# A change to a kernel

A Trainium2 kernel in raw Bass. Each change is traced through the code before it is run; then its result is given, and at the end why.

## The inputs

The reference program's inputs, by name, type and shape:

~~~text
L0_attn_x: float32 [1, 2048, 512]
L0_attn_W_DQ: float32 [128, 512]
L0_attn_W_UQ: float32 [2048, 128]
L0_attn_W_QR: float32 [1024, 128]
L0_attn_W_DKV: float32 [128, 512]
L0_attn_W_UK: float32 [2048, 128]
L0_attn_W_UV: float32 [2048, 128]
L0_attn_W_KR: float32 [64, 512]
L0_attn_W_O: float32 [512, 2048]
L0_ffn_weight: float32 [512, 512]
L0_ffn_lora_A: float32 [8, 16, 512]
L0_ffn_lora_B: float32 [8, 512, 16]
L0_ffn_router_w: float32 [8, 512]
~~~

## The kernel

This version passes the check below. Parts that the changes do not touch are left out, as marked.

~~~python
from contextlib import ExitStack
import concourse.bass as bass
from concourse import mybir
from concourse.alu_op_type import AluOpType as ALU
ACT = mybir.ActivationFunctionType
AX = mybir.AxisListType
F32 = mybir.dt.float32
F32R = mybir.dt.float32r
P = 128
SEQ = 2048
DIM = 512
KC = DIM // P
TILES = SEQ // P
HEADS = 16
LAT = 128
ROT = 64
HALF = ROT // 2
EXPERTS, RANK = 8, 16
# ... lines 19 to 21 left out
QK_SCALE = (P + ROT) ** -0.5
# ... lines 23 to 27 left out
GT = GROUP * P
# ... lines 29 to 35 left out
SMALL = C_Q - C_A
COUPLES = TILES // 2
CT = 2 * P
UNITS = 2 * COUPLES
UHEADS = HEADS // 2
HQ = UHEADS * CT
HW = HQ // 2
HH = UHEADS // 2
SK = 4 * P
SV = 2 * P
def since(eng, sem, count):
    if not isinstance(count, int) or count > 0:
# ... lines 48 to 78 stand in the diff
        def sb(name, shape, dt=F32):
            return ctx.enter_context(nc.sbuf_tensor(name, shape, dt))
        def ps(name, shape):
            return ctx.enter_context(nc.psum_tensor(name, shape, F32))
        def sem(name):
            return ctx.enter_context(nc.semaphore(name))
# ... lines 85 to 105 left out
        prod = [[w_stage[:, 2 * n + m // 2, (m % 2) * 512:(m % 2 + 1) * 512] for m in range(4)] for n in range(2)]
        rot_f = [x_all[:, 8 + 2 * n:10 + 2 * n, :] for n in range(2)]
        rot_hl = [x_all[:, 4 * n:4 * n + 4, :].bitcast(F32R).rearrange("p (w e) n -> p w e n", w=2) for n in range(2)]
# ... lines 109 to 138 left out
        turned = sem("turned")
# ... lines 140 to 165 left out
        block = ctx.enter_context(nc.Block())
# ... lines 167 to 218 left out
        def _(pool):
            nc.gpsimd.memset(ident[:, :], 0.0).then_inc(cleared, 1)
            nc.gpsimd.memset(keep.causal[:, :], P_MAX).then_inc(cleared, 1)
            nc.gpsimd.memset(eps[:, :], EPS).then_inc(constants, 1)
            for e in range(EXPERTS):
                nc.gpsimd.memset(order[:, e:e + 1], float(EXPERTS - e)).then_inc(constants, 1)
            for t in (keep.cos, keep.sin, raw(keep.cq_h[:, :]), raw(keep.cq_l[:, :])):
                nc.gpsimd.memset(t[:, SEQ:SEQ + CT], 0.0).then_inc(constants, 1)
            pool.wait_ge(cleared, 2)
            nc.gpsimd.affine_select(out=ident[:, :], in_=ident[:, :], compare_op=ALU.not_equal, fill=1.0,
                                    base=0, pattern=[[-1, P]], channel_multiplier=1).then_inc(constants, 1)
            nc.gpsimd.affine_select(out=keep.causal[:, :], in_=keep.causal[:, :], compare_op=ALU.is_ge, fill=0.0,
                                    base=0, pattern=[[1, CT]], channel_multiplier=-1).then_inc(constants, 1)
            nc.gpsimd.memset(keep.ones[:, :], 1.0).then_inc(constants, 1)
# ... lines 233 to 549 left out
FULL, CORNER, LATE = range(3)
class Unit:
    def __init__(self, couple, par, added):
        self.couple, self.par = couple, par
# ... lines 554 to 556 left out
        self.has_next = not (last and par == 1)
        self.has_second = not last
        self.next_couple = couple + par
def sweep(eng, pair):
    def two(t, unit, k, prev):
        pair(t, unit, k, 0, FULL, prev)
        pair(t + 1, unit, k + 1, 1, FULL, FULL)
    def units(m, before, added, prev):
        for par in range(2):
            unit = Unit(m, par, added + par * (4 * m + 2))
            t = before + par * (2 * m + 2)
            pair(t, unit, 2 * m, 0, CORNER, prev)
            pair(t + 1, unit, 2 * m + 1, 1, LATE, CORNER)
            prev = LATE
# ... lines 571 to 579 stand in the diff
    eng.reg_mov(done, 12)
    eng.reg_mov(adds, 16)
    with eng.Fori(2, COUPLES - 1) as m:
        units(m, eng.snap(done, min_val=12, max_val=PAIRS), eng.snap(adds, min_val=16, max_val=2 * PAIRS), FULL)
        eng.reg_add(done, done, 4 * m + 4)
        eng.reg_add(adds, adds, 8 * m + 4)
    before = PAIRS - 4 * COUPLES
    units(COUPLES - 1, before, 2 * before - 2 * (UNITS - 2), FULL)
# ... lines 588 to 594 stand in the diff
            return ctx.enter_context(nc.sbuf_tensor(name, shape, dt))
        def sem(name):
# ... lines 597 to 617 stand in the diff
        exp_done = sem("exp_done")
        clipped = sem("clipped")
        high_done = sem("high_done")
        begun = sem("begun")
        summed = sem("summed")
        split = sem("split")
        weighed = sem("weighed")
        out_read = sem("out_read")
# ... lines 626 to 632 left out
        passed = sem("passed")
        scattered = sem("scattered")
        first_scattered = sem("first_scattered")
        summed_up = sem("summed_up")
        sums_read = sem("sums_read")
# ... lines 638 to 648 stand in the diff
                eng.dma_start(raw(rot_hh[par][rows:rows + ROT, :]).rearrange("r (q n) -> r q n", q=4),
                               mine[:, 0, :, :].rearrange("a (q f) (e n) -> (f e) (a q) n", q=4, e=2)).then_inc(signal, 16)
            for c in range(2):
# ... lines 652 to 654 left out
        def _(sp):
            loads_before = sp.alloc_register("loads_before")
            def pair(t, unit, k, slot, kind, prev):
                loaded = 16 * t
                if not isinstance(t, int):
                    sp.reg_mov(loads_before, loaded)
                    loaded = sp.snap(loads_before, min_val=0, max_val=16 * PAIRS)
                since(sp, scored, 2 * (t - 1))
                since(sp, keys_in, loaded)
                sp.dma_start(raw(key_slot[slot][:, :]), one_of(keys, k)).then_inc(keys_in, 16)
# ... lines 665 to 675 stand in the diff
                for c in range(2):
                    rest = slice((1 - c) * ROT, (2 - c) * ROT)
                    nc.gpsimd.memset(chunks(raw(rot_l0[n][rest, :]))[:, :, c, :], 0.0).then_inc(zeroed, 1)
            def store(n):
                pool.wait_ge(out_read, 2 * n + 2)
                pool.dma_start(one_of(heads_out, n), head_rows[:, :]).then_inc(heads_stored, 16)
                pool.wait_ge(sums_read, n + 1)
                pool.dma_start(one_of(sums_out, n).rearrange("(q g) t -> q (g t)", g=2),
                               sums[0:P:32, :]).then_inc(sums_stored, 16)
            queries = pool.alloc_register("queries")
            pool.reg_mov(queries, 3)
            def during(n, par, first=False, has_next=True, has_second=True):
                if has_next:
                    since(pool, passed, 16 * n)
                    pool.wait_ge(q_scored, queries)
                    pool.reg_add(queries, queries, 2)
                    gather(pool, n + 1, 1 - par, scattered)
                if not first:
                    store(n - 1)
                if has_second:
                    pool.wait_ge(r_step, 4 * n + 4)
                    pool.dma_start(turned[bass.ds(n + 2, 1), :, :, :].rearrange("a w p n -> p (a w) n"),
                                   raw(rot_hl[:, :, :, :]).rearrange("p w e n -> p w (e n)")).then_inc(passed, 16)
            during(0, 0, first=True)
            during(1, 1)
# ... lines 701 to 716 stand in the diff
                tokens = bass.ds(couple * CT, CT)
                for h in range(HH):
                    head = heads * UHEADS + half * HH + h
# ... lines 720 to 722 left out
                    mm = pe.matmul(out, keep.absorb_l[:, w], keep.cq_h[:, tokens], start=False, stop=True)
                mm.then_inc(q_scored, 1)
            def rotary(couple, heads):
                tokens = bass.ds(couple * CT, CT)
                for n in range(4):
# ... lines 728 to 731 left out
                    mm = pe.matmul(out, keep.qr_l[:, w], keep.cq_h[:, tokens], start=False, stop=True)
                mm.then_inc(r_scored, 1)
            def sum_up(par, bank):
                for q in range(4):
                    mm = pe.matmul(bank[q * 32:(q + 1) * 32, :], keep.ones[:, :],
                                   total[par][:, q * 512:(q + 1) * 512], start=True, stop=True)
                mm.then_inc(summed_up, 1)
# ... lines 739 to 761 left out
            ROWS = (slice(0, ROT), slice(ROT, P))
# ... lines 763 to 816 left out
            def pair(t, unit, k, slot, kind, prev):
# ... lines 818 to 827 left out
                if kind == CORNER:
                    pe.wait_ge(q_split, 2 * n + 2)
                    pe.wait_ge(first_scattered, 16 * SPREADS)
# ... lines 831 to 836 stand in the diff
                    pe.wait_ge(values_in, 16 * t)
# ... lines 838 to 843 stand in the diff
                    if prev == CORNER:
                        since(pe, out_read, 2 * n)
                    weigh(t - 1, 1, 1 - slot, prev, kind == CORNER, n if prev == CORNER and unit.has_second else None)
                if kind == CORNER:
                    if prev is not None:
                        pe.wait_ge(summed, unit.added)
                        pe.wait_ge(out_read, 2 * n - 1)
                        sum_up(1 - par, out_ps[:, 0, :])
                    if unit.has_next:
# ... lines 853 to 858 stand in the diff
                    if unit.has_second:
                        since(pe, out_read, 2 * n)
                        rotary(unit.couple + 1, par)
# ... lines 862 to 874 stand in the diff
                act.wait_ge(q_scored, 2 * unit + half + 1)
                nc.scalar.copy(q_h[par][:, half * HW:(half + 1) * HW], score_ps[:, half, :]).then_inc(q_high, 1)
            def read_out(unit, half):
                if half == 0:
                    since(act, heads_stored, 16 * unit)
                nc.scalar.copy(head_rows[:, half * HW:(half + 1) * HW],
                               out_ps[:, 2 * half:2 * half + 2, :]).then_inc(out_read, 1)
            def read_sums(n, bank):
                act.wait_ge(summed_up, n + 1)
                since(act, sums_stored, 16 * n)
                nc.scalar.copy(sums[:, :], bank[:, 0:512]).then_inc(sums_read, 1)
            def pair(t, unit, k, slot, kind, prev):
                n, par = unit.n, unit.par
                width = HW // 2 if kind == LATE else HW
                def exponential(half):
# ... lines 890 to 895 left out
                    if kind == CORNER and prev is not None:
                        act.wait_ge(summed, unit.added + half - 1)
                    nc.scalar.activation(prob[half][:, 0:width], score_ps[:, half, 0:width], ACT.Exp,
                                         scale=QK_SCALE).then_inc(exp_done, 1)
                def high(half):
                    act.wait_ge(clipped, 2 * t + half + 1)
                    since(act, weighed, 2 * t + half - 1)
                    nc.scalar.copy(prob_h[half][:, 0:width], prob[half][:, 0:width]).then_inc(high_done, 1)
                def begin(half):
                    since(act, summed_up, n - 1)
                    act.wait_ge(clipped, 2 * t + half + 1)
                    nc.scalar.copy(total[par][:, half * HW:(half + 1) * HW], prob[half][:, :]).then_inc(begun, 1)
                if kind != CORNER:
# ... lines 909 to 914 stand in the diff
                    act.wait_ge(weighed, 2 * t - 1)
                    read_out(n - 1, 0)
# ... lines 917 to 920 left out
                if prev is not None:
                    read_sums(n - 1, out_ps[:, 0, :])
                    act.wait_ge(weighed, 2 * t)
                    read_out(n - 1, 1)
# ... lines 925 to 939 stand in the diff
                dve.wait_ge(q_high, 2 * unit + half + 1)
                cols = slice(half * HW, (half + 1) * HW)
                nc.vector.tensor_tensor(q_l[par][:, cols], score_ps[:, half, :], q_h[par][:, cols],
                                        ALU.subtract).then_inc(q_split, 1)
            def turn(n, couple):
                dve.wait_ge(r_scored, n + 1)
                tokens = bass.ds(couple * CT, CT)
                cos, sin = (w[:, tokens].unsqueeze(1).to_broadcast([P, 2, CT]) for w in (keep.cos, keep.sin))
                even, odd = (out_ps[:, 2 + eo, :].rearrange("p (g t) -> p g t", g=2) for eo in range(2))
                for out, rows, angle in zip(prod, (even, even, odd, odd), (cos, sin, sin, cos)):
                    nc.vector.tensor_tensor(out[:, :].rearrange("p (g t) -> p g t", g=2), rows, angle,
                                            ALU.mult).then_inc(r_read, 1)
# ... lines 952 to 985 left out
            def pair(t, unit, k, slot, kind, prev):
# ... lines 987 to 990 left out
                if prev == FULL:
                    dve.wait_ge(summed, unit.added - 2 if kind == CORNER else unit.added + 2 * k)
# ... lines 993 to 998 left out
                if kind == FULL:
                    dve.wait_ge(summed, unit.added + 2 * k + 1)
                if kind != CORNER:
                    add(t, par, 0, kind)
                low(t, 1, kind)
                if kind == CORNER:
# ... lines 1005 to 1010 stand in the diff
                    if kind == LATE and isinstance(unit.couple, int) and unit.couple == 0:
                        add_turned(n)
                        split_turned(n)
                    if kind == FULL and prev == LATE:
# ... lines 1015 to 1200 stand in the diff
                finish(2 * n, 0, n)
# ... lines 1202 to 1219 stand in the diff
            gates(TILES - 1, 1)
            finish(TILES - 2, 0, COUPLES - 1)
            finish(TILES - 1, 1, COUPLES - 1)
def program(nc, x, w_all, w_uq, w_uk, w_qr, lora_b, w_uv, w_o, cos, sin, out):
    keys = nc.dram_tensor("keys", [TILES, P, SK], F32, kind="Internal").ap()
    values = nc.dram_tensor("values", [TILES, P, SV], F32, kind="Internal").ap()
    linear = nc.dram_tensor("linear", [TILES, P, DIM], F32, kind="Internal").ap()
    heads_rows = nc.dram_tensor("heads_rows", [UNITS, P, HQ], F32, kind="Internal").ap()
    sums = nc.dram_tensor("sums_rows", [UNITS, UHEADS, CT], F32, kind="Internal").ap()
    inverses = nc.dram_tensor("inverses", [UNITS, UHEADS, CT], F32, kind="Internal").ap()
    turned = nc.dram_tensor("turned", [UNITS, 2, P, 1024], F32, kind="Internal").ap()
    with ExitStack() as ctx:
        with ExitStack() as first_phases:
# ... lines 1233 to 1240 stand in the diff
    x = L0_attn_x.reshape(SEQ, DIM)
    kr_even, kr_odd = L0_attn_W_KR[0::2], L0_attn_W_KR[1::2]
    w_all = np.concatenate([L0_ffn_weight, L0_ffn_lora_A.reshape(ER, DIM), L0_ffn_router_w, L0_attn_W_DKV,
# ... lines 1244 to 1256 left out
def kernel(**inputs):
# ... lines 1258 to 1262 left out
    args = [nc.dram_tensor(n, a.shape, mybir.dt.from_np(a.dtype), kind="ExternalInput").ap() for n, a in arrays.items()]
    args.append(nc.dram_tensor("out", (SEQ, DIM), F32, kind="ExternalOutput").ap())
    program(nc, *args)
    result = run_bass_kernel_spmd(nc, [arrays], core_ids=[0])
    return result.results[0]["out"].reshape(1, SEQ, DIM)
~~~

## The check

Each version is built for the chip and then run in the instruction-level simulator with its race detector on. The run must end, and the outputs must be finite and agree with the reference within bounds. A version can fail by a data race, a semaphore race, a deadlock, NaN or inf, wrong values, a read of memory that it has not written, or a refusal by the build. The simulator fills memory that was never written with NaN and refuses most reads of bytes that still belong to an earlier tile.

## Change 1, to the kernel above

~~~diff
--- before.py
+++ after.py
@@ -48,31 +48,37 @@
         eng.wait_ge(sem, count)
 def raw(ap):
     return ap.bitcast(F32)
+WO_FIRST = 13
+def homes(nc, ctx, side, words, sets):
+    made = []
+    for tensors in sets:
+        with ExitStack() as lent:
+            made.append([lent.enter_context(nc.sbuf_tensor(name, [P, width], dt, side=side)) for name, width, dt in tensors])
+    ctx.enter_context(nc.sbuf_tensor("home_of_" + sets[0][0][0], [P, words], F32, side=side))
+    return made
 class Persistent:
     def __init__(self, nc, ctx):
         def sb(name, shape, dt):
             return ctx.enter_context(nc.sbuf_tensor(name, shape, dt))
-        self.cos = sb("cos", [P, SEQ + CT], F32)
-        self.sin = sb("sin", [P, SEQ + CT], F32)
-        self.absorb_h = sb("absorb_h", [P, HQ], F32R)
-        self.absorb_l = sb("absorb_l", [P, HQ], F32R)
-        self.qr_h = sb("qr_h", [P, 2 * GT], F32R)
-        self.qr_l = sb("qr_l", [P, 2 * GT], F32R)
-        self.cq_h = sb("cq_h", [P, SEQ + CT], F32R)
-        self.cq_l = sb("cq_l", [P, SEQ + CT], F32R)
+        ((self.cos, self.sin, self.qr_h, self.qr_l), (self.wo_first,),
+         (self.rows_h, self.rows_l, self.scale, self.x_in)) = homes(nc, ctx, "left", 2 * (SEQ + CT) + 4 * GT, (
+            (("cos", SEQ + CT, F32), ("sin", SEQ + CT, F32), ("qr_h", 2 * GT, F32R), ("qr_l", 2 * GT, F32R)),
+            (("wo_first", WO_FIRST * DIM, F32),),
+            (("rows_h0", HQ, F32R), ("rows_l0", HQ, F32R), ("scale0", HQ, F32), ("x_in0", DIM, F32))))
+        ((self.absorb_h, self.absorb_l, self.cq_h, self.cq_l),
+         (self.merged_h, self.x_in1)) = homes(nc, ctx, "left", 2 * HQ + 2 * (SEQ + CT), (
+            (("absorb_h", HQ, F32R), ("absorb_l", HQ, F32R), ("cq_h", SEQ + CT, F32R), ("cq_l", SEQ + CT, F32R)),
+            (("merged_h", HEADS * DIM, F32R), ("x_in1", DIM, F32))))
         self.causal = sb("causal", [P, CT], F32)
         self.ones = sb("ones", [P, 32], F32)
 class Top:
     def __init__(self, nc, ctx):
         self.head_rows = ctx.enter_context(nc.sbuf_tensor("head_rows", [P, HQ], F32, side="right"))
         self.sums = ctx.enter_context(nc.sbuf_tensor("sums", [P, 512], F32, side="right"))
-        with ExitStack() as lent:
-            self.q_h, self.q_l, self.rot_hh, self.rot_l0 = (
-                lent.enter_context(nc.sbuf_tensor(name, [P, HQ], F32R, side="right"))
-                for name in ("q_h0", "q_l0", "rot_hh0", "rot_l0"))
-            self.total = lent.enter_context(nc.sbuf_tensor("total0", [P, HQ], F32, side="right"))
-        self.wo = ctx.enter_context(nc.sbuf_tensor("wo", [P, HEADS, DIM], F32, side="right"))
-        self.uv = ctx.enter_context(nc.sbuf_tensor("uv", [P, HEADS, LAT], F32, side="right"))
+        (self.q_h, self.q_l, self.rot_hh, self.rot_l0), (self.merged_l,) = homes(nc, ctx, "right", 4 * HQ, (
+            (("q_h0", HQ, F32R), ("q_l0", HQ, F32R), ("rot_hh0", HQ, F32R), ("rot_l00", HQ, F32R)),
+            (("merged_l", HEADS * DIM, F32R),)))
+        (self.total,), (self.rows,) = homes(nc, ctx, "right", HQ, ((("total0", HQ, F32),), (("rows0", HQ, F32),)))
 def prepare(nc, keep, x, w_all, w_uq, w_uk, w_qr, lora_b, cos, sin, keys, values, linear, turned_out):
     ctx = ExitStack()
     with ctx:
@@ -571,9 +577,12 @@
             if not (isinstance(m, int) and m == 0):
                 two(t + 2, unit, 0, LATE)
                 prev = FULL
+                closing = isinstance(m, int) and m == COUPLES - 1
                 if not (isinstance(m, int) and m == 1):
-                    with eng.Fori(1, m) as n:
+                    with eng.Fori(1, m - 1 if closing else m) as n:
                         two(t + 2 + 2 * n, unit, 2 * n, FULL)
+                if closing:
+                    two(t + 2 * m, unit, 2 * m - 2, FULL)
     units(0, 0, 0, None)
     units(1, 4, 4, LATE)
     done, adds = eng.alloc_register("pairs_done"), eng.alloc_register("adds_done")
@@ -588,7 +597,7 @@
 PAIRS = 2 * COUPLES * (COUPLES + 1)
 EARLY = UNITS - 2
 SPREADS = 4
-def attend(nc, keep, top, keys, values, turned, w_uv, w_o, heads_out, sums_out, inverses):
+def attend_and_combine(nc, keep, top, keys, values, turned, w_uv, w_o, heads_out, sums_out, inverses, x, linear, out):
     ctx = ExitStack()
     with ctx:
         def sb(name, shape, dt=F32):
@@ -597,21 +606,38 @@
             return ctx.enter_context(nc.semaphore(name))
         key_slot = [sb(f"key_slot{n}", [P, SK], F32R) for n in range(2)]
         value_slot = [sb(f"value_slot{n}", [P, SV], F32R) for n in range(2)]
-        q_h = [top.q_h, sb("q_h1", [P, HQ], F32R)]
-        q_l = [top.q_l, sb("q_l1", [P, HQ], F32R)]
-        rot_hh = [top.rot_hh, sb("rot_hh1", [P, HQ], F32R)]
-        rot_l0 = [top.rot_l0, sb("rot_l01", [P, HQ], F32R)]
+        (q_h1, q_l1, rot_hh1, rot_l01), (rows_h1, rows_l1, lin_in1, gate1, late_sums) = homes(nc, ctx, "left", 4 * HQ, (
+            (("q_h1", HQ, F32R), ("q_l1", HQ, F32R), ("rot_hh1", HQ, F32R), ("rot_l01", HQ, F32R)),
+            (("rows_h1", HQ, F32R), ("rows_l1", HQ, F32R), ("lin_in1", DIM, F32), ("gate1", DIM, F32), ("late_sums", CT, F32))))
+        q_h, q_l, rot_hh, rot_l0 = [top.q_h, q_h1], [top.q_l, q_l1], [top.rot_hh, rot_hh1], [top.rot_l0, rot_l01]
         prob = [sb(f"prob{n}", [P, HW]) for n in range(2)]
         prob_h = [sb(f"prob_h{n}", [P, HW], F32R) for n in range(2)]
         prob_l = [sb(f"prob_l{n}", [P, HW], F32R) for n in range(2)]
         total = [top.total, sb("total1", [P, HQ])]
         head_rows, sums = top.head_rows, top.sums
-        prod = [sb(f"prod{n}", [P, 512]) for n in range(4)]
-        rot_f = sb("rot_f", [P, 2, 512])
-        rot_hl = sb("rot_hl", [P, 2, 2, 512], F32R)
+        (*prod, rot_f, rot_hl), (wo_rest, uv_flat), (rows1, scale1, lin_in0, gate0) = homes(nc, ctx, "left", 10 * 512, (
+            (*((f"prod{n}", 512, F32) for n in range(4)), ("rot_f", 2 * 512, F32), ("rot_hl", 4 * 512, F32R)),
+            (("wo_rest", (HEADS - WO_FIRST) * DIM, F32), ("uv", HEADS * LAT, F32)),
+            (("rows1", HQ, F32), ("scale1", HQ, F32), ("lin_in0", DIM, F32), ("gate0", DIM, F32))))
+        rot_f = rot_f[:, :].rearrange("p (e n) -> p e n", e=2)
+        rot_hl = rot_hl[:, :].rearrange("p (w e n) -> p w e n", w=2, e=2)
         early_sums = sb("early_sums", [EARLY * UHEADS, CT])
         score_ps = ctx.enter_context(nc.psum_tensor("score_ps", [P, 2, HW], F32))
         out_ps = ctx.enter_context(nc.psum_tensor("out_ps", [P, 4, 512], F32))
+        def by_heads(ap, width):
+            return ap.rearrange("p (h n) -> p h n", n=width)
+        wo_parts = [by_heads(keep.wo_first[:, :], DIM), by_heads(wo_rest[:, :], DIM)]
+        wo = [wo_parts[h // WO_FIRST][:, h % WO_FIRST, :] for h in range(HEADS)]
+        uv = by_heads(uv_flat[:, :], LAT)
+        merged_h, merged_l = by_heads(keep.merged_h[:, :], DIM), by_heads(top.merged_l[:, :], DIM)
+        rows, scale, rows_h, rows_l = ([by_heads(ap[:, :], P) for ap in pair] for pair in (
+            (top.rows, rows1), (keep.scale, scale1), (keep.rows_h, rows_h1), (keep.rows_l, rows_l1)))
+        x_in, lin_in, gate = ([ap[:, :] for ap in pair] for pair in (
+            (keep.x_in, keep.x_in1), (lin_in0, lin_in1), (gate0, gate1)))
+        late_sums = late_sums[0:(UNITS - EARLY) * UHEADS, :]
+        result = [sb(f"result{n}", [P, DIM]) for n in range(2)]
+        merge_ps = [score_ps[:, b // 2, (b % 2) * DIM:(b % 2 + 1) * DIM] for b in range(4)]
+        sum_ps = [score_ps[:, par, 0:DIM] for par in range(2)]
         zeroed = sem("zeroed")
         keys_in, values_in = sem("keys_in"), sem("values_in")
         scored = sem("scored")
@@ -638,11 +664,33 @@
         weights_in = sem("weights_in")
         early_in, inverted, inverses_out = sem("early_in"), sem("inverted"), sem("inverses_out")
         heads_stored, sums_stored = sem("heads_stored"), sem("sums_stored")
+        last_stored = sem("last_stored")
+        late_in, late_out = sem("late_in"), sem("late_out")
+        merged = sem("merged")
+        merge_high = sem("merge_high")
+        merge_split = sem("merge_split")
+        rows_in = [sem(f"rows_in{n}") for n in range(2)]
+        scale_in = [sem(f"scale_in{n}") for n in range(2)]
+        scale_spread = [sem(f"scale_spread{n}") for n in range(2)]
+        gate_in = [sem(f"gate_in{n}") for n in range(2)]
+        scaled = sem("scaled")
+        rows_high = sem("rows_high")
+        rows_split = sem("rows_split")
+        sigmoid = sem("sigmoid")
+        gated = sem("gated")
+        projected = [sem(f"projected{n}") for n in range(2)]
+        times = [sem(f"times{n}") for n in range(2)]
+        finished = sem("finished")
+        stored = [sem(f"stored{n}") for n in range(2)]
         block = ctx.enter_context(nc.Block())
         def one_of(ap, n):
             return ap[bass.ds(n, 1), :, :].rearrange("a p n -> (a p) n")
         def chunks(ap):
             return ap.rearrange("r (h c n) -> r h c n", h=2, c=2)
+        x_tiles = x.rearrange("(t p) n -> t p n", p=P)
+        out_tiles = out.rearrange("(t p) n -> t p n", p=P)
+        def closes(unit, kind, k, before):
+            return not unit.has_next and kind == FULL and isinstance(k, int) and k == 2 * unit.couple - before
         def gather(eng, n, par, signal):
             mine = turned[bass.ds(n, 1), :, :, :]
             for rows in (0, ROT):
@@ -665,11 +713,67 @@
                 since(sp, weighed, 2 * (t - 1))
                 since(sp, values_in, loaded)
                 sp.dma_start(raw(value_slot[slot][:, :]), one_of(values, k)).then_inc(values_in, 16)
+                if not unit.has_next and kind == FULL and isinstance(k, int) and k == 1:
+                    sp.wait_ge(merge_split, HEADS)
+                    sp.wait_ge(summed_up, UNITS - 1)
+                    sp.wait_ge(heads_stored, 16 * (UNITS - 2))
+                    sp.wait_ge(inverses_out, 16)
+                    for par in range(2):
+                        load_rows(par, par)
+                        load_scale(par, par)
+                    load_rest(0, 0)
+            def load_rows(t, par):
+                since(sp, rows_split, 2 * (t - 1))
+                tokens = slice(par * P, (par + 1) * P)
+                for half in range(2):
+                    unit, heads = bass.ds(t - par + half, 1), slice(half * UHEADS, (half + 1) * UHEADS)
+                    sp.dma_start(rows[par][:, heads, :], heads_out[unit, :, :].rearrange(
+                        "a p (h t) -> (a p) h t", t=CT)[:, :, tokens]).then_inc(rows_in[par], 16)
+            def load_scale(t, par):
+                sp.dma_start(scale[par][0:1, :, :], inverses[bass.ds(t - par, 2), :, par * P:(par + 1) * P].rearrange(
+                    "u h t -> (u h) t").unsqueeze(0)).then_inc(scale_in[par], 16)
+            def load_rest(t, par):
+                since(sp, finished, t - 1)
+                sp.dma_start(x_in[par], one_of(x_tiles, t)).then_inc(gate_in[par], 16)
+                sp.dma_start(lin_in[par], one_of(linear, t)).then_inc(gate_in[par], 16)
+            def store(t, par):
+                sp.wait_ge(finished, t + 1)
+                sp.dma_start(one_of(out_tiles, t), result[par][:, :]).then_inc(stored[par], 16)
+            def tile(t, par):
+                load_rows(t + 2, par)
+                load_scale(t + 2, par)
+                load_rest(t + 2, par)
+                store(t, par)
             sweep(sp, pair)
+            load_rows(2, 0)
+            load_scale(2, 0)
+            sp.wait_ge(scored, 2 * PAIRS)
+            load_rest(1, 1)
+            load_rows(3, 1)
+            load_scale(3, 1)
+            sp.wait_ge(out_read, 2 * UNITS)
+            sp.dma_start(one_of(heads_out, UNITS - 1), head_rows[:, :]).then_inc(last_stored, 16)
+            sp.wait_ge(sums_read, UNITS)
+            sp.dma_start(sums_out[UNITS - 1].rearrange("(q g) t -> q (g t)", g=2), sums[0:P:32, :]).then_inc(last_stored, 16)
+            sp.wait_ge(sums_stored, 16 * (UNITS - 1))
             sp.wait_ge(heads_stored, 16 * (UNITS - 1))
-            sp.wait_ge(sums_stored, 16 * (UNITS - 1))
-            sp.wait_ge(weights_in, 32)
-            sp.wait_ge(inverses_out, 16)
+            sp.wait_ge(last_stored, 32)
+            sp.dma_start(late_sums, sums_out[EARLY:UNITS].rearrange("u h t -> (u h) t")).then_inc(late_in, 16)
+            for par in range(2):
+                load_rest(2 + par, par)
+                store(par, par)
+            sp.wait_ge(inverted, 2)
+            sp.dma_start(inverses[EARLY:UNITS].rearrange("u h t -> (u h) t"), late_sums).then_inc(late_out, 16)
+            with sp.Fori(1, COUPLES - 2) as n:
+                for par in range(2):
+                    tile(2 * n + par, par)
+            sp.wait_ge(late_out, 16)
+            for par in range(2):
+                tile(TILES - 4 + par, par)
+            for par in range(2):
+                store(TILES - 2 + par, par)
+            for par in range(2):
+                sp.wait_ge(stored[par], 16 * COUPLES)
         @block.gpsimd
         def _(pool):
             for n in range(2):
@@ -701,16 +805,41 @@
             with pool.Fori(1, COUPLES - 1) as m:
                 for par in range(2):
                     during(2 * m + par, par)
+            pool.wait_ge(passed, 16 * (UNITS - 2))
+            pool.dma_start(wo_parts[0], w_o[:, 0:WO_FIRST, :]).then_inc(weights_in, 16)
+            pool.dma_start(wo_parts[1], w_o[:, WO_FIRST:HEADS, :]).then_inc(weights_in, 16)
+            pool.dma_start(uv, w_uv.rearrange("p (h l) -> p h l", h=HEADS)).then_inc(weights_in, 16)
             during(UNITS - 2, 0, has_second=False)
             pool.wait_ge(sums_stored, 16 * EARLY)
             pool.dma_start(early_sums[:, :], sums_out[0:EARLY].rearrange("u h t -> (u h) t")).then_inc(early_in, 16)
-            pool.wait_ge(scored, 2 * (PAIRS - 2 * COUPLES) + 1)
-            pool.dma_start(top.wo[:, :, :], w_o).then_inc(weights_in, 16)
             during(UNITS - 1, 1, has_next=False, has_second=False)
-            pool.wait_ge(summed_up, UNITS - 1)
-            pool.dma_start(top.uv[:, :, :], w_uv.rearrange("p (h l) -> p h l", h=HEADS)).then_inc(weights_in, 16)
             pool.wait_ge(inverted, 1)
             pool.dma_start(inverses[0:EARLY].rearrange("u h t -> (u h) t"), early_sums[:, :]).then_inc(inverses_out, 16)
+            def spread(par):
+                nc.gpsimd.partition_broadcast(scale[par], scale[par][0:1, :, :], channels=P).then_inc(scale_spread[par], 1)
+            pool.wait_ge(scale_in[0], 16)
+            spread(0)
+            pool.wait_ge(rows_in[0], 32)
+            pool.wait_ge(scale_spread[0], 1)
+            for half in range(2):
+                heads = slice(half * UHEADS, (half + 1) * UHEADS)
+                nc.gpsimd.tensor_tensor(rows[0][:, heads, :], rows[0][:, heads, :], scale[0][:, heads, :],
+                                        ALU.mult).then_inc(scaled, 1)
+            pool.wait_ge(scale_in[1], 16)
+            spread(1)
+            for half in range(2):
+                heads = slice(half * UHEADS, (half + 1) * UHEADS)
+                pool.wait_ge(rows_high, half + 1)
+                nc.gpsimd.tensor_tensor(rows_l[0][:, heads, :], rows[0][:, heads, :], rows_h[0][:, heads, :],
+                                        ALU.subtract).then_inc(rows_split, 1)
+            loaded = [pool.alloc_register(f"loaded{n}") for n in range(2)]
+            for register in loaded:
+                pool.reg_mov(register, 32)
+            with pool.Fori(1, COUPLES):
+                for par in range(2):
+                    pool.wait_ge(scale_in[par], loaded[par])
+                    pool.reg_add(loaded[par], loaded[par], 16)
+                    spread(par)
         @block.tensor
         def _(pe):
             def latent(couple, heads, half):
@@ -831,6 +960,8 @@
                     since(pe, scattered, 16 * SPREADS * n)
                 if kind == LATE and unit.has_next:
                     pe.wait_ge(q_split, 2 * n + 3)
+                if kind == LATE and not unit.has_next:
+                    pe.wait_ge(merge_split, HEADS - 2)
                 since(pe, exp_done, 2 * t - 1)
                 scores(0, par, slot, kind)
                 if prev in (LATE, FULL):
@@ -838,6 +969,8 @@
                     weigh(t - 1, 0, 1 - slot, prev, kind == CORNER)
                 if kind == LATE and unit.has_next:
                     pe.wait_ge(q_split, 2 * n + 4)
+                if kind == LATE and not unit.has_next:
+                    pe.wait_ge(merge_split, HEADS)
                 since(pe, exp_done, 2 * t)
                 scores(1, par, slot, kind)
                 if prev is not None:
@@ -853,6 +986,13 @@
                         for half in range(2):
                             pe.wait_ge(exp_done, 2 * t + 1 + half)
                             latent(unit.next_couple, 1 - par, half)
+                    else:
+                        pe.wait_ge(weights_in, 48)
+                        for h in range(HEADS):
+                            if h % 2 == 0 and h < 4:
+                                pe.wait_ge(exp_done, 2 * t + 1 + h // 2)
+                            since(pe, merge_split, h - 3)
+                            pe.matmul(merge_ps[h % 4], uv[:, h, :], wo[h], start=True, stop=True).then_inc(merged, 1)
                     pe.wait_ge(values_in, 16 * (t + 1))
                     since(pe, sums_read, n)
                     weigh(t, 0, slot, CORNER, False)
@@ -862,13 +1002,29 @@
             latent(0, 0, 0)
             latent(0, 0, 1)
             pe.wait_ge(zeroed, 4)
+            def project(t, par):
+                for half in range(2):
+                    pe.wait_ge(rows_split, 2 * t + half + 1)
+                    for h in range(half * UHEADS, (half + 1) * UHEADS):
+                        pe.matmul(sum_ps[par], rows_h[par][:, h, :], merged_h[:, h, :], start=(h == 0), stop=False)
+                        pe.matmul(sum_ps[par], rows_h[par][:, h, :], merged_l[:, h, :], start=False, stop=False)
+                        mm = pe.matmul(sum_ps[par], rows_l[par][:, h, :], merged_h[:, h, :],
+                                       start=False, stop=(h == HEADS - 1))
+                mm.then_inc(projected[par], 1)
             sweep(pe, pair)
+            pe.wait_ge(exp_done, 2 * PAIRS - 1)
+            project(0, 0)
             pe.wait_ge(values_in, 16 * PAIRS)
             for half in range(2):
                 weigh(PAIRS - 1, half, 1, FULL, True)
+            pe.wait_ge(summed, 2 * (PAIRS - UNITS))
+            sum_up(1, score_ps[:, 0, DIM:2 * DIM])
             pe.wait_ge(exp_done, 2 * PAIRS)
-            pe.wait_ge(summed, 2 * (PAIRS - UNITS))
-            sum_up(1, score_ps[:, 0, 0:512])
+            project(1, 1)
+            with pe.Fori(1, COUPLES) as n:
+                for par in range(2):
+                    pe.wait_ge(times[par], n)
+                    project(2 * n + par, par)
         @block.scalar
         def _(act):
             def latent_high(unit, par, half):
@@ -909,6 +1065,8 @@
                     for half in range(2):
                         exponential(half)
                         high(half)
+                        if closes(unit, kind, k, 2):
+                            high_half(0, 0, half)
                     return
                 exponential(0)
                 if prev is not None:
@@ -925,15 +1083,42 @@
                 if unit.has_next:
                     latent_high(n + 1, 1 - par, 0)
                     latent_high(n + 1, 1 - par, 1)
+                else:
+                    for h in range(HEADS):
+                        act.wait_ge(merged, h + 1)
+                        nc.scalar.copy(merged_h[:, h, :], merge_ps[h % 4]).then_inc(merge_high, 1)
                 begin(1)
+            def high_half(t, par, half):
+                heads = slice(half * UHEADS, (half + 1) * UHEADS)
+                act.wait_ge(scaled, 2 * t + half + 1)
+                nc.scalar.copy(rows_h[par][:, heads, :], rows[par][:, heads, :]).then_inc(rows_high, 1)
+            def high_rows(t, par, n):
+                since(act, projected[par], n)
+                for half in range(2):
+                    high_half(t, par, half)
+            def gates(par, n):
+                act.wait_ge(gate_in[par], 32 * (n + 1))
+                since(act, times[par], n)
+                nc.scalar.activation(gate[par], lin_in[par], ACT.Sigmoid).then_inc(sigmoid, 1)
             gather(act, 0, 0, first_scattered)
             for half in range(2):
                 latent_high(0, 0, half)
             sweep(act, pair)
+            high_rows(1, 1, 0)
+            high_rows(2, 0, 1)
             for half in range(2):
                 act.wait_ge(weighed, 2 * PAIRS - 1 + half)
                 read_out(UNITS - 1, half)
-            read_sums(UNITS - 1, score_ps[:, 0, :])
+            read_sums(UNITS - 1, score_ps[:, 0, DIM:2 * DIM])
+            gates(0, 0)
+            gates(1, 0)
+            gates(0, 1)
+            high_rows(3, 1, 1)
+            gates(1, 1)
+            with act.Fori(2, COUPLES) as n:
+                for par in range(2):
+                    high_rows(2 * n + par, par, n)
+                    gates(par, n)
         @block.vector
         def _(dve):
             def latent_low(unit, par, half):
@@ -1005,6 +1190,13 @@
                     if unit.has_next:
                         latent_low(n + 1, 1 - par, 0)
                         latent_low(n + 1, 1 - par, 1)
+                    else:
+                        dve.wait_ge(early_in, 16)
+                        nc.vector.reciprocal(early_sums[:, :], early_sums[:, :]).then_inc(inverted, 1)
+                        for h in range(HEADS):
+                            dve.wait_ge(merge_high, h + 1)
+                            nc.vector.tensor_tensor(merged_l[:, h, :], merge_ps[h % 4], merged_h[:, h, :],
+                                                    ALU.subtract).then_inc(merge_split, 1)
                     if unit.has_second:
                         turn(n, unit.couple + 1)
                 if unit.has_second:
@@ -1015,186 +1207,33 @@
                         add_turned(n)
                     if kind == FULL and isinstance(k, int) and k == 1:
                         split_turned(n)
-                if not unit.has_next and kind == FULL and isinstance(k, int) and k == 1:
-                    dve.wait_ge(early_in, 16)
-                    nc.vector.reciprocal(early_sums[:, :], early_sums[:, :]).then_inc(inverted, 1)
             latent_low(0, 0, 0)
             latent_low(0, 0, 1)
             sweep(dve, pair)
             dve.wait_ge(summed, 2 * (PAIRS - UNITS) - 2)
             add(PAIRS - 1, 1, 1, FULL)
-def combine(nc, top, x, heads_in, sums_in, inverses, linear, out):
-    ctx = ExitStack()
-    with ctx:
-        def sb(name, shape, dt=F32):
-            return ctx.enter_context(nc.sbuf_tensor(name, shape, dt))
-        def sem(name):
-            return ctx.enter_context(nc.semaphore(name))
-        SCALED, SPLIT = (4, 7), (10, 13)
-        late_sums = sb("late_sums", [(UNITS - EARLY) * UHEADS, CT])
-        merged_h = sb("merged_h", [P, HEADS, DIM], F32R)
-        merged_l = sb("merged_l", [P, HEADS, DIM], F32R)
-        rows = [sb(f"rows{n}", [P, HEADS, P]) for n in range(2)]
-        scale = [sb(f"scale{n}", [P, HEADS, P]) for n in range(2)]
-        rows_h = [sb(f"rows_h{n}", [P, HEADS, P], F32R) for n in range(2)]
-        rows_l = [sb(f"rows_l{n}", [P, HEADS, P], F32R) for n in range(2)]
-        x_in = [sb(f"x_in{n}", [P, DIM]) for n in range(2)]
-        lin_in = [sb(f"lin_in{n}", [P, DIM]) for n in range(2)]
-        gate = [sb(f"gate{n}", [P, DIM]) for n in range(2)]
-        result = [sb(f"result{n}", [P, DIM]) for n in range(2)]
-        merge_ps = ctx.enter_context(nc.psum_tensor("merge_ps", [P, 4, DIM], F32))
-        sum_ps = ctx.enter_context(nc.psum_tensor("sum_ps", [P, 2, DIM], F32))
-        last_stored = sem("last_stored")
-        sums_loaded = sem("sums_loaded")
-        inverted = sem("inverted")
-        inverses_stored = sem("inverses_stored")
-        merged = sem("merged")
-        merge_high = sem("merge_high")
-        merge_split = sem("merge_split")
-        rows_in = [sem(f"rows_in{n}") for n in range(2)]
-        scale_in = [sem(f"scale_in{n}") for n in range(2)]
-        scale_spread = [sem(f"scale_spread{n}") for n in range(2)]
-        gate_in = [sem(f"gate_in{n}") for n in range(2)]
-        scaled = sem("scaled")
-        rows_high = sem("rows_high")
-        rows_split = sem("rows_split")
-        sigmoid = sem("sigmoid")
-        gated = sem("gated")
-        projected = [sem(f"projected{n}") for n in range(2)]
-        times = [sem(f"times{n}") for n in range(2)]
-        finished = sem("finished")
-        stored = [sem(f"stored{n}") for n in range(2)]
-        block = ctx.enter_context(nc.Block())
-        def tile_of(ap, t):
-            return ap[bass.ds(t, 1), :, :].rearrange("a p n -> (a p) n")
-        x_tiles = x.rearrange("(t p) n -> t p n", p=P)
-        out_tiles = out.rearrange("(t p) n -> t p n", p=P)
-        @block.sync
-        def _(sp):
-            def load_rows(t, par):
-                since(sp, rows_split, 2 * (t - 1))
-                tokens = slice(par * P, (par + 1) * P)
-                for half in range(2):
-                    unit, heads = bass.ds(t - par + half, 1), slice(half * UHEADS, (half + 1) * UHEADS)
-                    sp.dma_start(rows[par][:, heads, :], heads_in[unit, :, :].rearrange(
-                        "a p (h t) -> (a p) h t", t=CT)[:, :, tokens]).then_inc(rows_in[par], 16)
-            def load_scale(t, par):
-                sp.dma_start(scale[par][0:1, :, :], inverses[bass.ds(t - par, 2), :, par * P:(par + 1) * P].rearrange(
-                    "u h t -> (u h) t").unsqueeze(0)).then_inc(scale_in[par], 16)
-            def load_rest(t, par):
-                since(sp, finished, t - 1)
-                sp.dma_start(x_in[par][:, :], tile_of(x_tiles, t)).then_inc(gate_in[par], 16)
-                sp.dma_start(lin_in[par][:, :], tile_of(linear, t)).then_inc(gate_in[par], 16)
-            def store(t, par):
-                sp.wait_ge(finished, t + 1)
-                sp.dma_start(tile_of(out_tiles, t), result[par][:, :]).then_inc(stored[par], 16)
-            for par in range(2):
-                load_rows(par, par)
-                load_scale(par, par)
-                load_rest(par, par)
-            sp.dma_start(tile_of(heads_in, UNITS - 1), top.head_rows[:, :]).then_inc(last_stored, 16)
-            sp.dma_start(sums_in[UNITS - 1].rearrange("(q g) t -> q (g t)", g=2), top.sums[0:P:32, :]).then_inc(last_stored, 16)
-            sp.wait_ge(last_stored, 32)
-            sp.dma_start(late_sums[:, :], sums_in[EARLY:UNITS].rearrange("u h t -> (u h) t")).then_inc(sums_loaded, 16)
-            sp.wait_ge(inverted, 1)
-            sp.dma_start(inverses[EARLY:UNITS].rearrange("u h t -> (u h) t"), late_sums[:, :]).then_inc(inverses_stored, 16)
-            sp.wait_ge(inverses_stored, 16)
-            with sp.Fori(0, COUPLES - 1) as n:
-                for par in range(2):
-                    load_rows(2 * n + par + 2, par)
-                    load_scale(2 * n + par + 2, par)
-                    load_rest(2 * n + par + 2, par)
-                    store(2 * n + par, par)
-            for par in range(2):
-                store(TILES - 2 + par, par)
-            for par in range(2):
-                sp.wait_ge(stored[par], 16 * COUPLES)
-        @block.gpsimd
-        def _(pool):
-            loaded = [pool.alloc_register(f"loaded{n}") for n in range(2)]
-            for register in loaded:
-                pool.reg_mov(register, 16)
-            with pool.Fori(0, COUPLES):
-                for par in range(2):
-                    pool.wait_ge(scale_in[par], loaded[par])
-                    pool.reg_add(loaded[par], loaded[par], 16)
-                    nc.gpsimd.partition_broadcast(scale[par][:, :, :], scale[par][0:1, :, :], channels=P).then_inc(scale_spread[par], 1)
-        @block.tensor
-        def _(pe):
-            for h in range(HEADS):
-                since(pe, merge_split, h - 3)
-                pe.matmul(merge_ps[:, h % 4, :], top.uv[:, h, :], top.wo[:, h, :], start=True, stop=True).then_inc(merged, 1)
-            def couple(n, first=False):
-                for par in range(2):
-                    t = 2 * n + par
-                    since(pe, times[par], n)
-                    for half in range(2):
-                        pe.wait_ge(rows_split, 2 * t + half + 1)
-                        for h in range(half * UHEADS, (half + 1) * UHEADS):
-                            if first and par == 0:
-                                pe.wait_ge(merge_split, h + 1)
-                            pe.matmul(sum_ps[:, par, :], rows_h[par][:, h, :], merged_h[:, h, :], start=(h == 0), stop=False)
-                            pe.matmul(sum_ps[:, par, :], rows_h[par][:, h, :], merged_l[:, h, :], start=False, stop=False)
-                            mm = pe.matmul(sum_ps[:, par, :], rows_l[par][:, h, :], merged_h[:, h, :],
-                                           start=False, stop=(h == HEADS - 1))
-                    mm.then_inc(projected[par], 1)
-            couple(0, first=True)
-            with pe.Fori(1, COUPLES) as n:
-                couple(n)
-        @block.scalar
-        def _(act):
-            def high_half(t, par, half):
-                heads = slice(half * UHEADS, (half + 1) * UHEADS)
-                act.wait_ge(scaled, 2 * t + half + 1)
-                nc.scalar.copy(rows_h[par][:, heads, :], rows[par][:, heads, :]).then_inc(rows_high, 1)
-            def high_rows(t, par, n):
-                since(act, projected[par], n)
-                for half in range(2):
-                    high_half(t, par, half)
-            def gates(par, n):
-                act.wait_ge(gate_in[par], 32 * (n + 1))
-                since(act, times[par], n)
-                nc.scalar.activation(gate[par][:, :], lin_in[par][:, :], ACT.Sigmoid).then_inc(sigmoid, 1)
-            for h in range(HEADS):
-                if h - 2 in SCALED:
-                    high_half(0, 0, SCALED.index(h - 2))
-                act.wait_ge(merged, h + 1)
-                nc.scalar.copy(merged_h[:, h, :], merge_ps[:, h % 4, :]).then_inc(merge_high, 1)
-            gates(0, 0)
-            high_rows(1, 1, 0)
-            gates(1, 0)
-            with act.Fori(1, COUPLES) as n:
-                for par in range(2):
-                    high_rows(2 * n + par, par, n)
-                    gates(par, n)
-        @block.vector
-        def _(dve):
-            def scale_half(par, n, half):
-                heads = slice(half * UHEADS, (half + 1) * UHEADS)
-                dve.wait_ge(rows_in[par], 32 * (n + 1))
-                dve.wait_ge(scale_spread[par], n + 1)
-                nc.vector.tensor_tensor(rows[par][:, heads, :], rows[par][:, heads, :], scale[par][:, heads, :],
-                                        ALU.mult).then_inc(scaled, 1)
-            def split_half(t, par, half):
-                heads = slice(half * UHEADS, (half + 1) * UHEADS)
-                dve.wait_ge(rows_high, 2 * t + half + 1)
-                nc.vector.tensor_tensor(rows_l[par][:, heads, :], rows[par][:, heads, :], rows_h[par][:, heads, :],
-                                        ALU.subtract).then_inc(rows_split, 1)
             def scale_rows(t, par, n):
                 for half in range(2):
-                    scale_half(par, n, half)
+                    heads = slice(half * UHEADS, (half + 1) * UHEADS)
+                    dve.wait_ge(rows_in[par], 32 * (n + 1))
+                    dve.wait_ge(scale_spread[par], n + 1)
+                    nc.vector.tensor_tensor(rows[par][:, heads, :], rows[par][:, heads, :], scale[par][:, heads, :],
+                                            ALU.mult).then_inc(scaled, 1)
                 for half in range(2):
-                    split_half(t, par, half)
+                    heads = slice(half * UHEADS, (half + 1) * UHEADS)
+                    dve.wait_ge(rows_high, 2 * t + half + 1)
+                    nc.vector.tensor_tensor(rows_l[par][:, heads, :], rows[par][:, heads, :], rows_h[par][:, heads, :],
+                                            ALU.subtract).then_inc(rows_split, 1)
             def gates(t, par):
                 dve.wait_ge(sigmoid, t + 1)
-                nc.vector.tensor_tensor(gate[par][:, :], gate[par][:, :], lin_in[par][:, :], ALU.mult).then_inc(gated, 1)
+                nc.vector.tensor_tensor(gate[par], gate[par], lin_in[par], ALU.mult).then_inc(gated, 1)
             def finish(t, par, n):
                 dve.wait_ge(projected[par], n + 1)
                 dve.wait_ge(gated, t + 1)
                 since(dve, stored[par], 16 * n)
-                nc.vector.tensor_tensor(result[par][:, :], sum_ps[:, par, :], gate[par][:, :], ALU.mult).then_inc(times[par], 1)
+                nc.vector.tensor_tensor(result[par][:, :], sum_ps[par], gate[par], ALU.mult).then_inc(times[par], 1)
                 dve.wait_ge(times[par], n + 1)
-                nc.vector.tensor_tensor(result[par][:, :], result[par][:, :], x_in[par][:, :], ALU.add).then_inc(finished, 1)
+                nc.vector.tensor_tensor(result[par][:, :], result[par][:, :], x_in[par], ALU.add).then_inc(finished, 1)
             def couple(n):
                 scale_rows(2 * n + 1, 1, n)
                 gates(2 * n + 1, 1)
@@ -1202,18 +1241,16 @@
                 scale_rows(2 * n + 2, 0, n + 1)
                 gates(2 * n + 2, 0)
                 finish(2 * n + 1, 1, n)
-            for h in range(HEADS):
-                if h in SCALED:
-                    scale_half(0, 0, SCALED.index(h))
-                if h in SPLIT:
-                    split_half(0, 0, SPLIT.index(h))
-                dve.wait_ge(merge_high, h + 1)
-                nc.vector.tensor_tensor(merged_l[:, h, :], merge_ps[:, h % 4, :], merged_h[:, h, :],
-                                        ALU.subtract).then_inc(merge_split, 1)
+            dve.wait_ge(rows_split, 2)
+            scale_rows(1, 1, 0)
+            scale_rows(2, 0, 1)
             gates(0, 0)
-            dve.wait_ge(sums_loaded, 16)
-            nc.vector.reciprocal(late_sums[:, :], late_sums[:, :]).then_inc(inverted, 1)
-            couple(0)
+            gates(1, 1)
+            finish(0, 0, 0)
+            gates(2, 0)
+            finish(1, 1, 0)
+            dve.wait_ge(late_in, 16)
+            nc.vector.reciprocal(late_sums, late_sums).then_inc(inverted, 1)
             with dve.Fori(1, COUPLES - 1) as n:
                 couple(n)
             scale_rows(TILES - 1, 1, COUPLES - 1)
@@ -1233,8 +1270,7 @@
             keep = Persistent(nc, first_phases)
             prepare(nc, keep, x, w_all, w_uq, w_uk, w_qr, lora_b, cos, sin, keys, values, linear, turned)
             top = Top(nc, ctx)
-            attend(nc, keep, top, keys, values, turned, w_uv, w_o, heads_rows, sums, inverses)
-        combine(nc, top, x, heads_rows, sums, inverses, linear, out)
+            attend_and_combine(nc, keep, top, keys, values, turned, w_uv, w_o, heads_rows, sums, inverses, x, linear, out)
 def layout(L0_attn_x, L0_attn_W_DQ, L0_attn_W_UQ, L0_attn_W_QR, L0_attn_W_DKV, L0_attn_W_UK, L0_attn_W_UV,
            L0_attn_W_KR, L0_attn_W_O, L0_ffn_weight, L0_ffn_lora_A, L0_ffn_lora_B, L0_ffn_router_w):
     import numpy as np
~~~

### Trace

1. The hunks in order.
- `homes` lends several tensor sets over one range. `Persistent` and `Top` use it.
- `units` peels the last trip of couple 7.
- `attend` and `combine` become one block. New are tensors `result0/1`, views `merge_ps` and `sum_ps` inside `score_ps`, and the combine semaphores.
- SP gains the loads at k == 1, the tile loops and the last stores.
- Pool loads weights earlier, does tile 0's multiply and subtract, and spreads scales.
- PE, ACT and DVE do the merge in unit 15's CORNER, then the projection.
- The old `combine` and its block boundary go.

2. Sizes in words. HQ is 2048. 13·512 = 6656 equals `2*(SEQ+CT)+4*GT` = 4608+2048 if GT is 512. GROUP is left out, but the third set is 3·2048+512 = 6656, which agrees. The second home is 8704 against 8192+512. Right: 8192 against 8192, and 2048 against 2048. The `q_h1` home is 8192 against 5376. The `prod` home is 5120 against 1536+2048 and against 2·2048+1024. Every set fits its home.

3. Space in bytes. Persistent is 6656+8704+256+32 = 15648 words. Top is 2048+512+8192+2048 = 12800. The block is 1024+512+8192+6144+2048+5120+256+1024 = 24320. The sum is 52768 words, 211072 bytes. The SBUF page of the Trainium skill gives about 208 KiB usable, so about 1,700 bytes remain. This fits unless the builder holds more back.

4. Is the peeled sweep still the same? For m = 7, par 1: before = 112, t = 128. CORNER is 128, LATE 129, then 130/131 with k 0/1. `Fori(1, 6)` covers t 132 to 141, k 2 to 11. The peel is t = 142, k = 12 and 13. The last t is 143 = PAIRS-1, so no pair is lost or doubled.

5. May Pool overwrite cos, sin, qr and prod with weights? `pool.wait_ge(passed, 16 * (UNITS - 2))` is 224: transfers of units 0 to 13. The last needed `r_step` 56, which follows `turn(13)` and through `r_scored` rotary 13. Units 14 and 15 have no second part. The split's inner lines are left out, but the transfer read the finished `rot_hl`. All earlier readers are behind the wait.

6. Merge in CORNER t = 128. PE waits `weights_in` 48, the total of three DMAs. h = 0 waits `exp_done` 257 and h = 2 waits 258, so both halves of `score_ps` have been read. h = 4 reuses bank 0 after `merge_split` 1; h = 15 waits 12. LATE half 0 waits 14 (h 12, 13 in banks 0, 1) and half 1 waits 16. No bank has two users at once.

7. What do the merge results overwrite? `merged_h` covers absorb and cq. Their last reads are latent 15, issued in unit 14's CORNER, and rotary 13, both before `merged` 1. `merged_l` covers `q_h0` to `rot_l00`, last read in unit 14's scores. DVE comes after `merge_high`, hence after `merged`. The TensorE page of the Trainium skill says matmuls complete in program order, so these reads have ended.

8. Could DVE's `early_in` wait block for ever? The load needs `sums_stored` 224, unit 13's store in `during(14)`. That needs `out_read` 28 and `sums_read` 14, from unit 14's CORNER, and `q_scored` 31, from latent 15 in the same CORNER. Nothing there comes from unit 15. It resolves.

9. SP stops in pair 131 on `merge_split` 16, `summed_up` 15, `heads_stored` 224 and `inverses_out` 16. The last needs `store(14)`, with `out_read` 30 and `sums_read` 15 from pair 128, and `inverted` 1. None needs keys past 131. `summed_up` 15 frees `total0` for `rows[0]`; `merge_split` 16 frees wo, uv and thus `scale0`, `rows1`, `scale1`, `x_in0`. Rows of units 0 and 1 are stored, since `read_out` serializes stores on `heads_stored`.

10. Tile 0. Pool waits `scale_in[0]` 16, spreads, waits `rows_in[0]` 32 and `scale_spread[0]` 1, and multiplies. ACT at k = 12 waits `scaled` 1 and 2. Pool waits `rows_high` 1 and 2, then raises `rows_split` to 2. Operands are all SBUF, legal for Pool. Can Pool and DVE increments of `scaled` and `rows_split` mix? `dve.wait_ge(rows_split, 2)` precedes every such DVE increment; they stay ordered.

11. PSUM at the tail. `project(0,0)` writes bank 0 after `exp_done` 287. `sum_up` uses bank 1, and `read_sums` reads that bank. `project(1,1)` uses bank 2 after 288. DVE reads banks 0 and 2 after `projected`, and PE rewrites them after `times[par] >= n`. Separate banks, and waits inside each.

12. Are `q_h1` and the rest of that home free for tile 1? ACT writes `rows_h1` after the last exponential, whose own wait line is left out but whose data are the last scores. DVE writes `rows_l1` after `rows_high` 3. SP fills `lin_in1` and `x_in1` after `scored` 288, `late_sums` later still.

13. Tail order. DVE scales tiles 1 and 2, and ACT converts them, tile 2 after `projected[0]` 1, which PE gives before weigh 143. ACT then reads out unit 15; SP's `last_stored` follows. ACT's gates give sigmoid 1 to 3, the third needing `load_rest(2,0)`, which waits `finished` 1. DVE does `finish(0)` before `gates(2,0)`. `project(1,1)` needs `rows_split` 4 and gives `finish(1)`. `late_in` needs no later DVE work. No cycle.

14. Loops. SP tiles 2 to 11 load 4 to 13; tiles 12 and 13 load 14 and 15 after `late_out`. Trip n = 1: `load_rows(4,0)` waits `rows_split` 6, `load_rest` waits `finished` 3. ACT starts at n = 2: tile 4 needs `projected[0]` 2. DVE couple 1 scales tile 3 after `rows_in[1]` 64 and `scale_spread[1]` 2; ACT converted it before its loop. Pool makes 1+7 spreads per parity, thresholds 32 to 128. SP ends on `stored` 128, eight stores each. `scale[0]` is reloaded only after `rows_split` shows its reader done.

15. The unit 15 rows and sums reach DRAM before use: `last_stored` 32, `heads_stored` 240 and `sums_stored` 240 precede `late_in` and tiles 14/15. `linear` comes from `prepare`, an earlier block whose end is left out.

16. Weighing: no fault was found. The riskiest new access is Pool's weight write over cos, sin, qr and prod, closed by `pool.wait_ge(passed, 16 * (UNITS - 2))`. What remains is the narrow space margin and unprinted lines. The forecast is that the version passes.

Verdict before the run: it passes the check (chance of passing: 80 in 100).

### Result

The version passed the check.

## Why change 1 passed

A near version failed with a semaphore race:

~~~text
SemaphoreRace: DVE (I-7916) increments semaphore 200:rows_split from 2 to 3 and is not ordered after PE (I-5520)'s wait for it >= 1, which can be met by Pool (I-2348) (incremented it to 1) and also by this update: on hardware the wait may pass after either.
~~~

From that version to this one:

~~~diff
--- before.py
+++ after.py
@@ -666,5 +666,5 @@
         heads_stored, sums_stored = sem("heads_stored"), sem("sums_stored")
         last_stored = sem("last_stored")
-        late_in = sem("late_in")
+        late_in, late_out = sem("late_in"), sem("late_out")
         merged = sem("merged")
         merge_high = sem("merge_high")
@@ -764,9 +764,9 @@
                 store(par, par)
             sp.wait_ge(inverted, 2)
-            sp.dma_start(inverses[EARLY:UNITS].rearrange("u h t -> (u h) t"), late_sums).then_inc(inverses_out, 16)
+            sp.dma_start(inverses[EARLY:UNITS].rearrange("u h t -> (u h) t"), late_sums).then_inc(late_out, 16)
             with sp.Fori(1, COUPLES - 2) as n:
                 for par in range(2):
                     tile(2 * n + par, par)
-            sp.wait_ge(inverses_out, 32)
+            sp.wait_ge(late_out, 16)
             for par in range(2):
                 tile(TILES - 4 + par, par)
@@ -1242,4 +1242,5 @@
                 gates(2 * n + 2, 0)
                 finish(2 * n + 1, 1, n)
+            dve.wait_ge(rows_split, 2)
             scale_rows(1, 1, 0)
             scale_rows(2, 0, 1)
~~~

The weakest place is `rows_split`. Pool raises it to 1 and 2 for tile 0, DVE raises it from 3 on, and PE waits for 1 in `project(0, 0)`.

In the near version nothing orders DVE's first increment after Pool's. It needs `rows_high` 3, which ACT can give after `scaled` reaches 3, whether or not Pool has finished `rows_l[0]`. The message names exactly this: DVE's update "from 2 to 3" and PE's wait for 1, which Pool's increment could also meet. On a chip a slow Pool subtract would then let PE read an unfinished `rows_l[0]` (not run).

The line that differs is `dve.wait_ge(rows_split, 2)` before `scale_rows(1, 1, 0)`. DVE's queue is in order, so its first update now comes after both Pool updates. PE's wait for 1 may still be unpassed then, but Pool alone has already met it. The rule behind the message: an increment that a `>=` wait does not count, but that could also help to meet it, must be ordered after the wait or after the increments that the wait counts.

The other two hunks move SP's late store from `inverses_out` to `late_out`; the message does not concern them. `scaled`, shared in the same way, is covered too: `rows_split` 2 needs `rows_high` 2, which needs `scaled` 2.

The trace in hindsight. The forecast was right. Step 10 decided it: it asked whether Pool and DVE increments of `scaled` and `rows_split` mix, and closed that with `dve.wait_ge(rows_split, 2)`, the line whose absence fails in the near version. It did not name PE's wait for 1, the one the message reports. Step 2 rested on the unprinted `GROUP`, steps 5, 12 and 15 partly on left-out lines, and step 3 on the builder holding nothing more back. The pass settles that the 211072 bytes fit, that the tail of steps 13 and 14 has no deadlock, and that no race was found over the lent ranges in the simulator.

To carry over. When one tile's work moves to another engine but both engines increment the same semaphore, check that the second engine's first increment is ordered after the first engine's full count, which is enough even if a third engine's low wait is still open, or after the waits that this count meets.
